# A change to a kernel

A Trainium2 kernel in raw Bass. Each change is traced through the code before it is run; then its result is given, and at the end why.

## The inputs

From the reference program:

~~~python
kernel_name = 'mk_decoder_postln_d4_seqx_r4_945b3a'
~~~

The reference program's inputs, by name, type and shape:

~~~text
x: float32 [16, 128, 256]
ctx_1024: float32 [16, 128, 256]
L0_attn_qkv_w: float32 [256, 768]
L0_attn_qkv_b: float32 [768]
L0_attn_out_w: float32 [256, 256]
L0_attn_out_b: float32 [256]
L0_attn_proj: float32 [16, 16, 64]
L0_xattn_Wq: float32 [256, 256]
L0_xattn_Wk: float32 [256, 256]
L0_xattn_Wv: float32 [256, 256]
L0_ffn_ln1_w: float32 [256]
L0_ffn_ln1_b: float32 [256]
L0_ffn_in_proj_w: float32 [768, 256]
L0_ffn_in_proj_b: float32 [768]
L0_ffn_out_proj_w: float32 [256, 256]
L0_ffn_out_proj_b: float32 [256]
L0_ffn_ln2_w: float32 [256]
L0_ffn_ln2_b: float32 [256]
L0_ffn_router_w: float32 [8, 256]
L0_ffn_w1: float32 [8, 256, 512]
L0_ffn_w2: float32 [8, 512, 256]
L1_attn_norm_w: float32 [256]
L1_attn_Wq: float32 [256, 256]
L1_attn_Wk: float32 [256, 128]
L1_attn_Wv: float32 [256, 128]
L1_attn_Wo: float32 [256, 256]
L1_attn_gate: float32 []
L1_attn_log_temperature: float32 []
L1_xattn_w: float32 [1, 1, 256]
L1_xattn_u: float32 [1, 1, 256]
L1_ffn_wr: float32 [256]
L1_ffn_br: float32 []
L1_ffn_W1: float32 [8, 256, 1024]
L1_ffn_b1: float32 [8, 1024]
L1_ffn_W2: float32 [8, 1024, 256]
L1_ffn_b2: float32 [8, 256]
L2_attn_qkv_w: float32 [256, 768]
L2_attn_c1: float32 []
L2_attn_c2: float32 []
L2_attn_conv1_w: float32 [4, 1, 3]
L2_attn_gn_g: float32 [4]
L2_attn_gn_b: float32 [4]
L2_attn_conv2_w: float32 [1, 4, 3]
L2_attn_conv2_b: float32 [1]
L2_attn_ch_w1: float32 [256, 64]
L2_attn_ch_b1: float32 [64]
L2_attn_ch_w2: float32 [64, 256]
L2_attn_ch_b2: float32 [256]
L2_attn_proj_w: float32 [256, 256]
L2_attn_proj_b: float32 [256]
L2_xattn_Wq: float32 [256, 256]
L2_xattn_bq: float32 [256]
L2_xattn_Wk: float32 [256, 256]
L2_xattn_bk: float32 [256]
L2_xattn_Wv: float32 [256, 256]
L2_xattn_bv: float32 [256]
L2_xattn_Wo: float32 [256, 256]
L2_xattn_bo: float32 [256]
L2_ffn_router_w: float32 [8, 256]
L2_ffn_router_bias: float32 [8]
L2_ffn_sw1: float32 [256, 512]
L2_ffn_sw3: float32 [256, 512]
L2_ffn_sw2: float32 [512, 256]
L2_ffn_ew1: float32 [8, 256, 256]
L2_ffn_ew2: float32 [8, 256, 256]
L3_attn_in_proj_w: float32 [1024, 256]
L3_attn_conv_w: float32 [512, 1, 4]
L3_attn_conv_b: float32 [512]
L3_attn_x_proj_w: float32 [544, 512]
L3_attn_dt_proj_w: float32 [512, 512]
L3_attn_dt_proj_b: float32 [512]
L3_attn_A_log: float32 [512, 16]
L3_attn_D: float32 [512]
L3_attn_out_proj_w: float32 [256, 512]
L3_ffn_k0: bool [512, 1024]
L3_ffn_k1: bool [1024, 1024]
L3_ffn_k2: bool [1024, 256]
L3_ffn_s0: float32 []
L3_ffn_s1: float32 []
L3_ffn_s2: float32 []
~~~

## The kernel

This version passes the check below. Parts that the changes do not touch are left out, as marked.

~~~python
from contextlib import ExitStack
import concourse.bass as bass
from concourse import mybir
F32 = mybir.dt.float32
BF16 = mybir.dt.bfloat16
I32 = mybir.dt.int32
U8 = mybir.dt.uint8
ALU = mybir.AluOpType
ACT = mybir.ActivationFunctionType
AX_X = mybir.AxisListType.X
P = 128
NB = 4
D = 256
FT = D // P
T = NB * P
NH, DH = 16, 16
# ... lines 17 to 23 left out
GROUPS = 4
ROWS = SEQUENCES * P
# ... lines 26 to 30 left out
class Chain:
    def __init__(self, eng, sem):
        self.eng, self.sem, self.n = eng, sem, 0
    def step(self, ins):
        self.n += 1
        ins.then_inc(self.sem, 1)
# ... lines 37 to 41 left out
class Net:
    def __init__(self, nc, cx, params, cols, consts):
        self.nc, self.cx, self.params, self.cols = nc, cx, params, cols
        def sb(name, shape, dt=F32):
            return cx.enter_context(nc.sbuf_tensor(name, shape, dt))
        self.x_all = sb("x_tokens", [P, SEQUENCES, D])
        self.xT_all = sb("x_features", [P, GROUPS, FT, T])
# ... lines 49 to 52 left out
        self.var = sb("ln_var_eps", [P, NB])
        self.rvar = sb("ln_inverse_var", [P, NB])
        self.rstd = sb("ln_rstd", [P, NB])
        self.spare = sb("table_load_output", [P, 8])
        self.table_loads = 0
        self.turn_next = False
        self.ident = sb("identity", [P, P])
# ... lines 60 to 65 left out
        self.before = sb("earlier_expert", [P, EXPERTS * EXPERTS])
# ... lines 67 to 71 left out
        self.w_room = [sb(f"weights{i}", [P, n]) for i, n in enumerate(cols["room"])]
        self.psum = cx.enter_context(nc.psum_tensor("bank", [P, 8, 512], F32))
        self.banks = [self.psum[:, i, :] for i in range(8)]
# ... lines 75 to 94 left out
        room, at = PLACES[sub]
# ... lines 96 to 102 left out
def seq(b):
    return slice(b * P, (b + 1) * P)
def transposes(pe, net, src, banks, done, src_ready=None, before=0):
# ... lines 106 to 115 left out
        mm = pe.matmul(out, w[:, f, m * P:(m + 1) * P], src[:, f, :], start=start and f == 0,
                       stop=stop and f == k - 1)
# ... lines 118 to 121 left out
        mm = pe.matmul(out, srcT[:, f, seq(b)], w[:, f, :], start=start and f == 0,
                       stop=stop and f == k - 1)
# ... lines 124 to 126 left out
class Finish:
    def __init__(self, net, signals, banks=(0, 1)):
        self.net, self.banks = net, banks
        self.var_ready, self.rstd_ready, self.x_ready, self.xT_in_psum = signals
    def run_dve(self, dve, chain, add, g=0):
        net, nc = self.net, self.net.nc
# ... lines 133 to 139 left out
        nc.vector.reciprocal(net.rvar[:], net.var[:]).then_inc(self.var_ready, 1)
        dve.wait_ge(self.rstd_ready, g + 1)
        for b in range(NB):
            nc.vector.tensor_scalar(net.x[:, b, :], net.r[:, b, :], net.mv[:, b, 0:1],
                                    net.rstd[:, b:b + 1], ALU.subtract, ALU.mult).then_inc(self.x_ready, 1)
# ... lines 145 to 147 left out
    def run_act(self, act, g=0):
        net, nc = self.net, self.net.nc
        if g == 0:
            load_table(net, ACT.Sqrt)
        act.wait_ge(self.var_ready, g + 1)
        nc.scalar.activation(net.rstd[:], net.rvar[:], ACT.Sqrt).then_inc(self.rstd_ready, 1)
        if net.turn_next:
            act.wait_ge(self.xT_in_psum, 2 * g + 1)
            nc.scalar.copy(net.xT[:, 0, :], net.banks[self.banks[0]][:]).then_inc(net.xT_taken, 1)
    def run_pe(self, pe, g=0):
        net = self.net
        if net.turn_next:
            if g:
                pe.wait_ge(net.xT_taken, 2 * g)
            transposes(pe, net, net.x, self.banks, self.xT_in_psum, self.x_ready, NB * g)
def load_table(net, func):
    net.table_loads += 1
    at = net.table_loads % 8
    net.nc.scalar.activation(net.spare[:, at:at + 1], net.ident[:, 0:1], func)
def aggregate_dve(net, chain):
    nc = net.nc
    for b in range(NB):
        chain.step(nc.vector.bn_aggr(net.mv[:, b, :], net.stats[:, b, :]))
    chain.settle()
    chain(nc.vector.tensor_scalar(net.var[:], net.mv[:, :, 1], EPS, None, ALU.add))
def inverse_root_dve(net, chain, out, of, room):
    nc = net.nc
# ... lines 175 to 178 left out
        chain(nc.vector.scalar_tensor_tensor(out=room, in0=room, scalar=-0.5, in1=of, op0=ALU.mult, op1=ALU.mult))
        chain(nc.vector.scalar_tensor_tensor(out=out, in0=room, scalar=1.5, in1=out, op0=ALU.add, op1=ALU.mult))
class Norms:
    def __init__(self, net, sb, name, rstd_ready):
        self.net, self.rstd_ready = net, rstd_ready
        self.stats, self.mv = sb(name + "_stats", [P, SEQUENCES, 6]), sb(name + "_mean_var", [P, SEQUENCES, 2])
        self.var, self.rstd, self.room = (sb(name + n, [P, SEQUENCES]) for n in ("_var", "_rstd", "_room"))
# ... lines 186 to 188 left out
        nc, of = self.net.nc, slice(NB * g, NB * (g + 1))
# ... lines 190 to 196 left out
    def normalise(self, engine, wait, n, out, src, done):
        wait(self.rstd_ready, n // NB + 1)
        engine.tensor_scalar(out, src, self.mv[:, n, 0:1], self.rstd[:, n:n + 1], ALU.subtract,
                             ALU.mult).then_inc(done, 1)
class Heads16:
    SIDE = (5, 6, 7)
    STEPS = SEQUENCES + 5
    def __init__(self, net, sub, signals, masked, scale, first, pieces, by_act, steps=STEPS):
        self.STEPS = steps
        self.net, self.masked, self.scale, self.first, self.pieces = net, masked, scale, first, pieces
# ... lines 207 to 211 left out
        self.number = {p: n for n, p in enumerate(order)}
# ... lines 213 to 234 left out
    def bank(self, name):
        return self.net.banks[self.SIDE[self.number[name] % 3]]
# ... lines 237 to 254 left out
        net, done = self.net, 0
# ... lines 256 to 310 left out
    def run_act(self, act, take, rest=None):
# ... lines 312 to 335 left out
    def run_dve(self, dve, chain, take, rest, between=None):
        net, nc = self.net, self.net.nc
# ... lines 338 to 372 left out
def project_beside(k):
    g, b = divmod(k, NB)
    first = [("v", 0, 0), ("v", 0, 1)] if k == 0 else []
# ... lines 376 to 379 left out
FIRST_PIECES = [(kind, 0, m) for kind in "kq" for m in range(4)]
# ... lines 381 to 392 left out
        mm = pe.matmul(out[0:EXPERTS, :], router[:, f, :], xT[:, f, :], start=f == 0, stop=f == FT - 1)
# ... lines 394 to 396 left out
        mm = pe.transpose(out[:, b * EXPERTS:(b + 1) * EXPERTS], rows[0:EXPERTS, seq(b)],
                          net.ident[0:EXPERTS, 0:EXPERTS])
# ... lines 399 to 401 left out
    kind, of = (("x", g - 2), ("c", g - 1), ("y", g - 1), ("", -1))[b]
# ... lines 403 to 405 left out
class Wkv:
    UNITS, PIECES = GROUPS * FT, 4
    def __init__(self, net, sb):
        self.net = net
# ... lines 410 to 418 left out
    def by_seq(self, ap):
        return ap.rearrange("p (b t) -> p b t", b=NB)
# ... lines 421 to 462 left out
        mult = self.decays[:, n % FT, :]
# ... lines 464 to 472 left out
    def piece_dve(self, dve, chain, n, i):
        nc, f, at = self.net.nc, n % FT, n - self.units[0]
# ... lines 475 to 481 left out
        elif i == 2:
            dve.wait_ge(self.scanned, 4 * (at + 1))
            for k, own in enumerate((self.ekv, self.ek)):
                total = self.scans[:, k, :, 0:P]
# ... lines 486 to 503 left out
        self.net, self.banks, self.by_act = net, banks, by_act
        self.filled, self.taken_act, self.taken_dve = signals
        self.number = {p: n for n, p in enumerate(order)}
# ... lines 507 to 510 left out
    def bank(self, name):
        return self.net.banks[self.banks[self.number[name] % len(self.banks)]]
# ... lines 513 to 537 left out
    def beside(k):
        of = (("x", (k - 8) // 2), ("y", (k - 4) // 2)) if k % 2 == 0 else (("v", k // 2 + 1), ("c", (k - 3) // 2))
        return [p for p in of if 0 <= p[1] < PAIRS]
# ... lines 541 to 555 left out
        side = Pieces(net, (5, 6, 7), sig[12:15], order, lambda name: name[0] in ("qk", "c", "x"))
# ... lines 557 to 559 left out
        last = NB * (GROUPS - 1)
# ... lines 561 to 637 left out
                def turn(n):
                    pe.wait_ge(copied, n + 1)
                    for t in range(4):
                        mm = pe.transpose(ctxT[:, seq(t)], slots_sb[n % 2][:, t, :], net.ident[:])
                    mm.then_inc(turned, 1)
# ... lines 643 to 786 left out
        added, rstd_ready, x_ready, dve_steps = sig[14:18]
# ... lines 788 to 796 left out
        last = NB * (GROUPS - 1)
# ... lines 798 to 831 left out
                def rest(k):
                    if k:
                        wkv.exp_act(act, k)
# ... lines 835 to 842 left out
                def rest(k):
                    wkv.pieces_dve(dve, chain, k)
                    n = k - 2
                    if 0 <= n < SEQUENCES:
                        dve.wait_ge(added, n + 1)
                        norms.take(chain, n, net.x_all[:, n, :])
                        if n % NB == NB - 1:
                            norms.root(chain, n // NB)
# ... lines 851 to 874 left out
        h_root, h_ready, xb_ready, x1_ready, base_ready, rstd_ready, x_ready, dve_steps = sig[14:22]
# ... lines 876 to 884 left out
        first = [("h", 0, 0), ("h", 0, 1)] + FIRST_PIECES + [("h", 1, 0), ("h", 1, 1)]
# ... lines 886 to 888 left out
        mx, total = sb("logit_max", [P, SEQUENCES]), sb("exp_sum", [P, SEQUENCES])
# ... lines 890 to 892 left out
        before, after = Norms(net, sb, "h", h_root), Norms(net, sb, "x", rstd_ready)
        cT = tiles(net.r[:].rearrange("p b d -> p (b d)"), FT)
        normed = net.normed_all
        last = NB * (GROUPS - 1)
# ... lines 897 to 903 left out
                def turn(out, src, g, f):
                    for b in range(NB):
                        mm = pe.transpose(out[:, seq(b)], src[:, b, f * P:(f + 1) * P], net.ident[:])
                    return mm
# ... lines 908 to 954 left out
                def rest(k):
                    for g in routed_in(k - 1, "shift"):
                        act.wait_ge(shifted_ready, g + 1)
                        nc.scalar.activation(prob[:], prob[:], ACT.Exp).then_inc(weighed, 1)
# ... lines 959 to 1094 left out
class Routing:
    def __init__(self, net, sb, name, top_k):
        self.net, self.top_k, self.cols = net, top_k, EXPERT_COLS[name]
# ... lines 1098 to 1109 left out
        self.expert, self.first, self.row = (sb(n, [P, self.tiles]) for n in ("tile_expert", "tile_first", "tile_row"))
# ... lines 1111 to 1131 left out
        mm = pe.matmul(bank[:, 0:n], self.net.ones[:], flat(self.sofar[:, of, :]), start=False, stop=True)
# ... lines 1133 to 1135 left out
    def take_dve(self, bank, of):
        nc, m = self.net.nc, of.stop - of.start
        ins = nc.vector.tensor_tensor(self.rank[:, of, :],
# ... lines 1139 to 1145 left out
        tt = nc.vector.tensor_tensor
# ... lines 1147 to 1160 left out
        tt = nc.vector.tensor_tensor
# ... lines 1162 to 1168 left out
        net, nc = self.net, self.net.nc
        tt, ts = nc.vector.tensor_tensor, nc.vector.tensor_scalar
# ... lines 1171 to 1178 left out
        number = net.tile_no[:, 0:self.tiles]
# ... lines 1180 to 1192 left out
        net, nc = self.net, self.net.nc
# ... lines 1194 to 1201 left out
class Sparse:
    XT, HIDDEN, OUT = (0, 1), (2, 3, 4, 7), (5, 6)
    def __init__(self, net, sub, name, signals, routing, n_hidden, func, rooms, scale=None, bias=False):
        top_k = routing.top_k
        self.net, self.name, self.top_k, self.n, self.func = net, name, top_k, n_hidden, func
        self.rooms, self.x_rooms, self.scale, self.bias = rooms, min(rooms, 4), scale, bias
# ... lines 1208 to 1217 left out
        room = sb("tile_weights", [P, max(rooms * self.cols, top_k * SEQUENCES * D)])
# ... lines 1219 to 1228 left out
        at = 2 * self.n * D + m
        return self.w[t % self.rooms][:, at:at + 1]
    def b2(self, t):
        at = 2 * self.n * D + self.n
# ... lines 1233 to 1236 left out
        net = self.net
# ... lines 1238 to 1274 left out
        net, nc = self.net, self.net.nc
        self.wait_stored(pool)
        net.rows_landed = [n + 16 * NB * self.top_k for n in net.rows_landed]
# ... lines 1278 to 1284 left out
        net, units = self.net, self.n // 2
        per_xT = 1 if self.scale is None else 2
        def turn(t):
            pe.wait_ge(self.x_loaded[t % self.x_rooms], 16 * (t // self.x_rooms + 1))
            if t >= 2:
                pe.wait_ge(self.xT_ready, per_xT * (t - 1))
            for f in range(FT):
                for j in range(2):
                    at = f * TILE + j * P
                    mm = pe.transpose(net.banks[self.XT[t % 2]][:, at:at + P],
                                      self.xt[t % self.x_rooms][:, j, f * P:(f + 1) * P], net.ident[:])
            mm.then_inc(self.xT_in_psum, 1)
# ... lines 1297 to 1325 left out
        net, units = self.net, self.n // 2
# ... lines 1327 to 1340 left out
    def run_dve(self, dve):
        net, nc = self.net, self.net.nc
# ... lines 1343 to 1355 left out
        for t in range(self.tiles):
# ... lines 1357 to 1362 left out
            if self.bias:
                ins = nc.vector.tensor_tensor(self.y[t % 2][:], bank,
# ... lines 1365 to 1369 left out
        net, nc = self.net, self.net.nc
# ... lines 1371 to 1384 left out
        self.net, self.slot_no, self.weight, self.rows = net, slot_no, weight, rows
# ... lines 1386 to 1391 left out
        net, nc = self.net, self.net.nc
# ... lines 1393 to 1413 left out
        self.net = net
        room = net.ctx_room[1][:].rearrange("p b d -> p (b d)")
        self.slot_no = [room[:, k * SEQUENCES:(k + 1) * SEQUENCES].bitcast(I32) for k in range(2)]
        self.weight = [room[:, k * SEQUENCES:(k + 1) * SEQUENCES] for k in range(2, 4)]
        at = 4 * SEQUENCES
# ... lines 1419 to 1479 left out
    net.homes = homes
# ... lines 1481 to 1487 left out
        self.net, self.rstd_ready = net, rstd_ready
# ... lines 1489 to 1491 left out
        self.var, self.rstd, self.room, self.shift = (sb("turn_" + n, [P, rounds, 4 * NB])
                                                      for n in ("var", "rstd", "room", "shift"))
# ... lines 1494 to 1530 left out
def l1_attn(net, prefetch):
# ... lines 1532 to 1534 left out
    with ExitStack() as sub:
# ... lines 1536 to 1567 left out
        SUMS, CT, WKV, Y = A, A[0:2], A[2:4], A[2:4]
        def x_of(g):
            return net.x_all[:, NB * g:NB * (g + 1), :]
# ... lines 1571 to 1751 left out
                def normalise(g, i, kind, done):
                    turns.wait(act, i)
                    for b in range(NB):
                        nc.scalar.activation(x_of(g)[:, b, :], x_of(g)[:, b, :], ACT.Identity,
                                             scale=turns.scale(i, kind, b),
                                             bias=turns.bias(i, kind, b)).then_inc(done, 1)
# ... lines 1758 to 1844 left out
                def residual(g):
                    for b in range(NB):
                        dve.wait_ge(y_ready, NB * g + PAIR_DONE[b])
                        x = x_of(g)[:, b, :]
                        stt(out=x, in0=x, scalar=2.0, in1=half(net, Y, b), op0=ALU.mult,
                            op1=ALU.add).then_inc(r_ready, 1)
                        dve.wait_ge(r_ready, NB * g + b + 1)
                        turns.take(chain, g + 1, turns.LN1, b, x)
# ... lines 1853 to 1970 left out
def l2_attn(net, prefetch):
# ... lines 1972 to 1975 left out
    ROWS = slice(0, CT_)
# ... lines 1977 to 2160 left out
def l2_xattn(net, prefetch):
# ... lines 2162 to 2164 left out
    with ExitStack() as sub:
        sig = net.signals(18)
        xb_ready, rstd_ready, x_ready, dve_steps = sig[14:]
# ... lines 2168 to 2172 left out
        x_all, last = net.x_all, NB * (GROUPS - 1)
        with nc.Block() as block:
# ... lines 2175 to 2178 left out
            def _(pe):
                pe.wait_ge(net.ready["l2_xattn"], 16)
                def turn(out, src, f):
                    for b in range(NB):
                        mm = pe.transpose(out[:, seq(b)], src[:, b, f * P:(f + 1) * P], net.ident[:])
                    return mm
# ... lines 2185 to 2206 left out
            def _(act):
                load_table(net, ACT.Exp)
                act.wait_ge(net.ready["l2_xattn"], 16)
                def take(src, kind, g, i):
                    if kind == "k":
                        return nc.scalar.activation(heads.kT[g % 2][:, i, :], src, ACT.Identity,
                                                    bias=w["bk"][:, i:i + 1])
                    if kind == "q":
                        return nc.scalar.activation(heads.qT[g % 2][:, i, :], src, ACT.Identity,
                                                    bias=w["bq"][:, i:i + 1])
# ... lines 2217 to 2219 left out
            def _(dve):
                chain = Chain(dve, dve_steps)
                dve.wait_ge(net.ready["l2_xattn"], 16)
                def take(src, kind, g, i):
                    if kind == "v":
                        bias = w["bv"].rearrange("p (h d) -> p h d", h=NH).unsqueeze(1)
# ... lines 2226 to 2233 left out
                def rest(k):
                    g, b = divmod(k, NB)
                    if b == 2 and 1 <= g <= GROUPS:
                        dve.wait_ge(heads.taken_dve, heads.dve_upto[heads.number["y", g - 1, 1]])
                        for n in range(NB * (g - 1), NB * g):
                            norms.take(chain, n, x_all[:, n, :])
                        norms.root(chain, g - 1)
                    if b == 2 and g == GROUPS:
                        dve.wait_ge(x_ready, last)
                        for n in range(last, SEQUENCES):
                            norms.normalise(nc.vector, dve.wait_ge, n, x_all[:, n, :], x_all[:, n, :], x_ready)
# ... lines 2245 to 2260 left out
def l2_ffn(net, prefetch):
# ... lines 2262 to 2264 left out
    with ExitStack() as sub:
# ... lines 2266 to 2275 left out
        total, usable, spare = (sb(n, [P, SEQUENCES]) for n in ("gate_sum", "usable", "spare"))
# ... lines 2277 to 2284 left out
        with nc.Block() as block:
# ... lines 2286 to 2341 left out
            def _(dve):
# ... lines 2343 to 2383 left out
                nc.vector.engine_nop().then_inc(table_ready, 1)
# ... lines 2385 to 2395 left out
                route.scatter_pool(pool, net.x_all, every)
    net.end_sublayer()
DI, STATES, TAPS = 512, 16, 4
DT_ = DI // P
# ... lines 2400 to 2420 stand in the diff
    def __init__(self, net, signals):
        self.net, (self.in_psum, self.steps) = net, signals
        room, at = PLACES["l3_attn"]
        w = {}
# ... lines 2425 to 2430 left out
    def run_pe(self, pe):
        pe.wait_ge(self.net.ready["l3_attn"], 16)
# ... lines 2433 to 2437 left out
    def run_act(self, act):
# ... lines 2439 to 2442 left out
        for k in range(DT_ * TAPS):
            net.nc.scalar.activation(self.taps[:, k, :], net.ident[:], ACT.Copy,
                                     scale=self.conv_w[:, k:k + 1]).then_inc(self.steps, 1)
        act.wait_ge(self.steps, DT_ + DT_ * TAPS)
def l3_attn(net, prefetch):
# ... lines 2448 to 2452 left out
    total = GROUPS * UNITS
    with ExitStack() as sub:
        sb = net.scratch(sub)
        u = [sb(f"conv_silu{i}", [P, DT_, T]) for i in range(3)]
        zs = sb("silu_z", [P, DT_, T])
        dt = sb("step", [P, DT_, T])
        dtu = sb("step_times_input", [P, DT_, T])
        ex, positive = sb("exp_minus_abs", [P, DT_, T]), sb("positive_part", [P, DT_, T])
        c_row = sb("c_rows", [P, STATES, T])
        ring = [sb(f"ring{i}", [P, 2, T]) for i in range(4)]
        PARTS = 6 * STATES
# ... lines 2464 to 2466 left out
        bc = [sb(f"b_and_c_parts{i}", [PARTS, T], BF16) for i in range(2)]
        pick = sb("pick_row", [PARTS, 2 * STATES], BF16)
        a = sb("minus_exp_a_log", [P, DT_ * STATES])
        spare = net.w_room[1 - PLACES["l3_attn"][0]]
        x_in = tiles(spare[:, 0:DT_ * T], DT_)
        one_ex = [spare[:, (DT_ + i) * T:(DT_ + i + 1) * T] for i in range(2)]
        SUMS, DECAY, SIDE, B_ROW = (0, 1), (2, 3), (4, 5), (6, 7)
        (filled, taken, part_ready, rest_ready, a_ready, tables_ready, u_ready, z_ready,
         bc_ready, ex_ready, lost_ready, positive_ready, log_ready, dt_ready, dtu_ready, b_in_psum, drive_ready,
         decay_ready, state_ready, out_ready, summed, y_taken, yz_ready, r_ready, var_ready, rstd_ready, x_ready,
         dve_steps, act_steps, c_stored, *c_loaded) = net.signals(38)
        C_SIGNALS = len(c_loaded)
        arrived = net.signals(39)[38]
        weights_of_step = StepWeights(net, net.signals(41)[39:])
# ... lines 2481 to 2487 stand in the diff
        rows_ = 2 * STATES
        def by_seq(ap):
            return ap.rearrange("p (b t) -> p b t", b=NB)
        def x_of(g):
            return net.x_all[:, g * NB:(g + 1) * NB, :]
        def gate_by_z(engine, wait, g, m):
            wait(z_ready, g + 1)
            wait(y_taken, DT_ * (g + 1))
            engine.tensor_tensor(u[g % 3][:, m, :], u[g % 3][:, m, :], zs[:, m, :], ALU.mult).then_inc(yz_ready, 1)
        def normalise(engine, wait, g, b):
            wait(rstd_ready, g + 1)
            engine.tensor_scalar(x_of(g)[:, b, :], net.r[:, b, :], net.mv[:, b, 0:1], net.rstd[:, b:b + 1],
                                 ALU.subtract, ALU.mult).then_inc(x_ready, 1)
        def wait_c(engine, n):
            engine.wait_ge(c_loaded[n % C_SIGNALS], 16 * (n // C_SIGNALS + 1))
        with nc.Block() as block:
            @block.tensor
            def _(pe):
                pe.wait_ge(net.ready["l3_attn"], 16)
                def side(*name):
                    n = number[name] = len(number)
                    if n >= 2:
# ... lines 2510 to 2515 stand in the diff
                def convolve(g, m):
                    pe.wait_ge(taken, number["in", g, m] + 1)
                    out = by_seq(side("conv", g, m)[:])
                    for back in range(TAPS):
                        mm = pe.matmul(out[:, :, back:], taps[:, m, TAPS - 1 - back, :],
                                       by_seq(x_in[:, m, :])[:, :, 0:P - back], start=back == 0, stop=True,
# ... lines 2522 to 2530 stand in the diff
                def step_project(g, m):
                    project(pe, side("step", g, m)[:], w_step, u[g % 3], m).then_inc(filled, 1)
                def y_project(g, i):
                    pe.wait_ge(yz_ready, DT_ * (g + 1))
                    out = side("y", g, i)
# ... lines 2536 to 2544 stand in the diff
                def spread_out(out, g, col):
                    pe.wait_ge(bc_ready, g + 1)
                    return pe.matmul(out[:], pick[:, col:col + 1].broadcast_to([PARTS, P]), bc[g % 2][:],
                                     start=True, stop=True)
# ... lines 2549 to 2561 left out
                def beside(n):
                    kind, g, i = side_work(n) or (None, 0, 0)
                    if kind == "y":
                        y_project(g, i)
                    elif kind == "bc":
                        bc_project(g)
                    elif kind == "step":
                        step_project(g, i)
                    elif kind == "z":
                        z_project(g, i)
                    elif kind == "in":
                        in_project(g, i)
                    elif kind == "conv":
# ... lines 2575 to 2615 stand in the diff
                for f in range(FT):
                    turn(GROUPS - 1, f)
            @block.scalar
            def _(act):
                chain = Chain(act, act_steps)
                act.wait_ge(net.ready["l3_attn"], 16)
                def bank(*name):
                    n = number[name]
                    act.wait_ge(filled, n + 1)
                    return net.banks[SIDE[n % 2]]
                def take_in(g, m):
                    nc.scalar.copy(x_in[:, m, :], bank("in", g, m)[:]).then_inc(taken, 1)
                def take_z(g, m):
                    if g:
                        act.wait_ge(yz_ready, DT_ * g)
                    nc.scalar.copy(zs[:, m, :], bank("z", g, m)[:]).then_inc(taken, 1)
                def take_conv(g, m):
                    nc.scalar.activation(u[g % 3][:, m, :], bank("conv", g, m)[:], ACT.Identity,
                                         bias=w["conv_b"][:, m:m + 1]).then_inc(taken, 1)
# ... lines 2635 to 2642 left out
                def middle_part(g):
                    act.wait_ge(rest_ready, 2 * g + 1)
                    nc.scalar.copy(part[:], bc_rest[1]).then_inc(part_ready, 1)
                    chain.step(nc.scalar.copy(bc[g % 2][rows_:2 * rows_, :], bc_rest[1]))
                def low_part(g):
                    act.wait_ge(rest_ready, 2 * g + 2)
                    chain.settle()
                    nc.scalar.copy(bc[g % 2][2 * rows_:3 * rows_, :], bc_rest[0]).then_inc(bc_ready, 1)
                def take_step(g, m):
                    n = DT_ * g + m
                    if g:
                        act.wait_ge(dt_ready, n - DT_ + 1)
                    if n >= 2:
                        act.wait_ge(positive_ready, n - 1)
                    src = bank("step", g, m)[:]
                    chain(nc.scalar.activation(ex[:, m, :], src, ACT.Abs, bias=w["dt_b"][:, m:m + 1]))
                    nc.scalar.activation(positive[:, m, :], src, ACT.Relu,
                                         bias=w["dt_b"][:, m:m + 1]).then_inc(taken, 1)
                    chain(nc.scalar.activation(ex[:, m, :], ex[:, m, :], ACT.Exp, scale=-1.0))
                    chain(nc.scalar.activation(one_ex[m % 2], ex[:, m, :], ACT.Identity, bias=1.0))
                    nc.scalar.activation(one_ex[m % 2], one_ex[m % 2], ACT.Identity, bias=-1.0).then_inc(ex_ready, 1)
                def take_y(g, i):
                    if g:
# ... lines 2666 to 2680 stand in the diff
                def root(g):
                    act.wait_ge(var_ready, g + 1)
                    nc.scalar.activation(net.rstd[:], net.rvar[:], ACT.Sqrt).then_inc(rstd_ready, 1)
                def decay(n):
                    g, half_, s = n // UNITS, n % UNITS // STATES, n % STATES
                    for j in range(2):
                        m = 2 * half_ + j
                        act.wait_ge(dt_ready, DT_ * g + m + 1)
                        if n:
                            act.wait_ge(state_ready, 2 * n + j - 1)
                        nc.scalar.activation(by_seq(net.banks[DECAY[j]][:])[:, :, 1:],
                                             by_seq(dt[:, m, :])[:, :, 1:], ACT.Exp,
                                             scale=a[:, m * STATES + s:m * STATES + s + 1]).then_inc(decay_ready, 1)
                def take_side(n):
# ... lines 2695 to 2697 left out
                    elif kind == "bc":
                        take_bc(g)
                    elif kind == "step":
                        take_step(g, i)
                    elif kind == "z":
                        take_z(g, i)
                    elif kind == "in":
                        take_in(g, i)
                    elif kind == "conv":
# ... lines 2707 to 2764 stand in the diff
                root(GROUPS - 1)
                for f in range(FT):
                    take_turned(GROUPS - 1, f)
            @block.vector
            def _(dve):
# ... lines 2770 to 2775 left out
                        stt(out=u[g % 3][:, m, :], in0=u[g % 3][:, m, :], scalar=w["d"][:, m:m + 1],
                            in1=net.banks[SUMS[j]][:], op0=ALU.mult, op1=ALU.add).then_inc(y_taken, 1)
                def statistics(g):
                    for b in range(NB):
                        dve.wait_ge(r_ready, 2 * g + b // 2 + 1)
# ... lines 2781 to 2787 stand in the diff
                    dve.wait_ge(dtu_ready, DT_ * g + 2 * half_ + 2)
                    if n >= 4:
                        dve.wait_ge(summed, n - 3)
                    tt(ring[n % 4][:], dtu[:, 2 * half_:2 * half_ + 2, :],
                       net.banks[B_ROW[n % 2]][:].unsqueeze(1).broadcast_to([P, 2, T]),
# ... lines 2793 to 2799 left out
                dve.wait_ge(net.ready["l3_attn"], 16)
                for k in range(3):
                    chain.step(nc.vector.tensor_copy(pick[rows_ * k:rows_ * (k + 1), :], net.ident[0:rows_, 0:rows_]))
                def arrive(g):
                    for b in range(NB):
                        n = NB * g + b
                        arrival.sum_dve(dve, chain, net.r[:, b, :], base[:, n, :], n, lambda r: chain.step(
                            nc.vector.bn_stats(net.stats[:, b, :], r)))
                    chain.settle()
                    aggregate_dve(net, chain)
                    inverse_root_dve(net, chain, net.rstd[:], net.var[:], net.rvar[:])
# ... lines 2811 to 2823 stand in the diff
                    if at == 1 and g >= 1:
                        gate_sums(g - 1, 1)
                    if at == 17:
                        gate_sums(g, 0)
                    if at == 18 and g >= 1:
# ... lines 2829 to 2833 left out
                for b in range(NB):
                    normalise(nc.vector, dve.wait_ge, GROUPS - 1, b)
            @block.gpsimd
            def _(pool):
                tt = nc.gpsimd.tensor_tensor
                def lost_part(g, m):
                    pool.wait_ge(ex_ready, DT_ * g + m + 1)
                    tt(one_ex[m % 2], one_ex[m % 2], ex[:, m, :], ALU.subtract).then_inc(lost_ready, 1)
                def positive_part(g, m):
                    pool.wait_ge(lost_ready, DT_ * g + m + 1)
                    tt(positive[:, m, :], positive[:, m, :], one_ex[m % 2], ALU.subtract).then_inc(positive_ready, 1)
                def step(g, m):
                    pool.wait_ge(log_ready, g + 1)
                    pool.wait_ge(positive_ready, DT_ * g + m + 1)
                    if g:
                        pool.wait_ge(decay_ready, 2 * ((g - 1) * UNITS + STATES * (m // 2 + 1)))
                    tt(dt[:, m, :], ex[:, m, :], positive[:, m, :], ALU.add).then_inc(dt_ready, 1)
                def step_times_input(g, m):
                    pool.wait_ge(dt_ready, DT_ * g + m + 1)
                    if g:
                        pool.wait_ge(drive_ready, (g - 1) * UNITS + STATES * (m // 2 + 1))
                    tt(dtu[:, m, :], dt[:, m, :], u[g % 3][:, m, :], ALU.mult).then_inc(dtu_ready, 1)
                def rest(g, k):
                    pool.wait_ge(taken, number["bc", g, 0] + 1)
                    pool.wait_ge(part_ready, 2 * g + k + 1)
                    if k:
                        pool.wait_ge(rest_ready, 2 * g + 1)
                        pool.wait_ge(c_stored, 16 * (g + 1))
                    tt(bc_rest[1 - k], bc_rest[k], bc[g % 2][0:rows_, :] if k == 0 else part[:],
                       ALU.subtract).then_inc(rest_ready, 1)
                def residual(g, i):
                    pool.wait_ge(taken, number["y", g, i] + 1)
                    tt(net.r[:, 2 * i:2 * i + 2, :], net.r[:, 2 * i:2 * i + 2, :],
                       x_of(g)[:, 2 * i:2 * i + 2, :], ALU.add).then_inc(r_ready, 1)
                def hold(g):
# ... lines 2869 to 2882 stand in the diff
                    if n % UNITS < STATES:
# ... lines 2884 to 2910 stand in the diff
            def _(sp):
                sp.wait_ge(arrived, SEQUENCES)
                prefetch(sp)
                for g in range(GROUPS):
                    sp.wait_ge(taken, number["bc", g, 0] + 1)
# ... lines 2916 to 2970 left out
def l3_ffn(net, prefetch):
    nc = net.nc
    w = net.weights("l3_ffn")
    with ExitStack() as sub:
        sb = net.scratch(sub)
        scale = sb("scales", [P, 2])
# ... lines 2977 to 2983 left out
        rest = [sb(f"hidden_rest{i}", [P, T]) for i in range(3)]
# ... lines 2985 to 2995 left out
        def bank(m):
            return net.banks[(m + 4) % 8]
        LAST = 16 * GROUPS
        with nc.Block() as block:
# ... lines 3000 to 3006 left out
            def _(pe):
# ... lines 3008 to 3010 left out
                def first(g):
# ... lines 3012 to 3021 left out
                def second(g):
# ... lines 3023 to 3058 left out
            def _(act):
# ... lines 3060 to 3067 left out
                for n in range(LAST):
# ... lines 3069 to 3077 left out
                    nc.scalar.activation(full[n % 3][:], bank(m)[:], ACT.Relu,
                                         scale=scale[:, n // 8 % 2:n // 8 % 2 + 1]).then_inc(full_ready, 1)
# ... lines 3080 to 3084 left out
            def _(dve):
# ... lines 3086 to 3111 left out
                def output(g):
                    net.use(g)
                    def add(b):
                        dve.wait_ge(y_ready, NB * g + PAIR_DONE[b])
                        ins = nc.vector.scalar_tensor_tensor(
# ... lines 3117 to 3162 left out
SUBLAYERS = ["l0_attn", "l0_xattn", "l0_ffn_attention", "l0_ffn_experts", "l1_attn", "l1_ffn",
             "l2_attn", "l2_xattn", "l2_ffn", "l3_attn", "l3_xattn", "l3_ffn"]
PLACES = {"l0_attn": (0, 0), "l0_xattn": (1, 0), "l0_ffn_attention": (0, 0), "l0_ffn_experts": (1, 0),
# ... lines 3166 to 3171 left out
def decoder(nc, x, ctx, out, params, cols, consts):
    with ExitStack() as cx:
# ... lines 3174 to 3181 left out
        net.ready = {s: cx.enter_context(nc.semaphore(f"{s}_weights_ready")) for s in SUBLAYERS}
# ... lines 3183 to 3478 left out
~~~

## The check

Each version is built for the chip and then run in the instruction-level simulator with its race detector on. The run must end, and the outputs must be finite and agree with the reference within bounds. A version can fail by a data race, a semaphore race, a deadlock, NaN or inf, wrong values, a read of memory that it has not written, or a refusal by the build. The simulator fills memory that was never written with NaN and refuses most reads of bytes that still belong to an earlier tile. The race detector takes semaphore waits and drains, with what follows from them, as order. Queue order serves between TensorE's matmuls and transposes, except in the row-tile case below; on another engine it does not order a compute instruction's write after an earlier compute instruction's read, whatever the distance. It also counts as data races, when nothing orders them, two engines on one PSUM bank and 32-partition quadrant, reads included; two matmuls from different row tiles of one tiling mode into one bank and quadrant; and two Pool instructions in which different Q7 cores both read or both write the same 16 partitions, the cores being counted from each operand's start partition. A wait on an engine's compute instruction covers its earlier compute instructions. Most reads of SBUF or PSUM bytes last written under another tensor's name are refused, padding included.

## Change 1, to the kernel above

~~~diff
--- before.py
+++ after.py
@@ -2400,21 +2400,26 @@
 UNITS = 2 * STATES
 def side_work(u):
     g, n = divmod(u, UNITS)
-    nxt, second = g + 1, g + 2
-    if n in (9, 11) and g >= 1:
-        return "y", g - 1, (n - 9) // 2
-    if n == 3 and nxt < GROUPS:
-        return "bc", nxt, 0
-    if n in (4, 6, 8, 10) and nxt < GROUPS:
-        return "step", nxt, (n - 4) // 2
-    if 12 <= n < 16:
-        return "z", g, n - 12
-    if 16 <= n < 20 and second < GROUPS:
-        return "in", second, n - 16
-    if n in (20, 22, 24, 26) and second < GROUPS:
-        return "conv", second, (n - 20) // 2
-    if n in (28, 30) and g >= 1:
-        return "turn", g - 1, (n - 28) // 2
+    nxt, last = g + 1, g - 1
+    if nxt < GROUPS:
+        if n < 4:
+            return "in", nxt, n
+        if n in (4, 6, 8, 10):
+            return "conv", nxt, (n - 4) // 2
+        if n == 15:
+            return "bc", nxt, 0
+        if n in (16, 18, 20, 22):
+            return "step", nxt, (n - 16) // 2
+    if 24 <= n < 28:
+        return "z", g, n - 24
+    if g == 0:
+        return {12: ("new", 2, 0), 13: ("new", 2, 1), 29: ("new", 3, 0), 31: ("new", 3, 1)}.get(n)
+    if n in (12, 13):
+        return "y", last, n - 12
+    if g >= 2 and n in (14, 17):
+        return "turn", g - 2, (n - 14) // 3
+    if g == GROUPS - 1 and n in (28, 30):
+        return "turn", last, (n - 28) // 2
     return None
 class StepWeights:
     BANKS = (2, 3, 4, 7)
@@ -2481,7 +2486,7 @@
         base = tiles(net.xT_all[:].rearrange("p g f t -> p (g f t)"), SEQUENCES)
         def rows_of(k, n):
             g, b = divmod(n, NB)
-            room = ring[g][:] if k else (zs, u[2])[g // 2][:, 2 * (g % 2):2 * (g % 2) + 2, :]
+            room = ring[2 * g + k][:] if g < 2 else (zs, u[2])[g - 2][:, 2 * k:2 * k + 2, :]
             return room.rearrange("p m t -> p (m t)")[:, b * D:(b + 1) * D]
         arrival = Arrival(net, *kept_for_arrival(net), rows_of)
         number = {}
@@ -2510,6 +2515,8 @@
                         pe.wait_ge(taken, n - 1)
                     return net.banks[SIDE[n % 2]]
                 def in_project(g, m):
+                    if m == 0:
+                        pe.wait_ge(taken, number["new", g, FT - 1] + 1)
                     project(pe, side("in", g, m)[:], w_in, net.xT_all[:, g, :, :], m).then_inc(filled, 1)
                 def z_project(g, m):
                     project(pe, side("z", g, m)[:], w_in, net.xT_all[:, g, :, :], DT_ + m).then_inc(filled, 1)
@@ -2522,9 +2529,9 @@
                                        skip_group_check=True)
                     mm.then_inc(filled, 1)
                 def bc_project(g):
-                    pe.wait_ge(u_ready, g + 1)
                     out = side("bc", g, 0)
                     for k in range(DT_):
+                        pe.wait_ge(u_ready, DT_ * g + k + 1)
                         mm = pe.matmul(out[0:2 * STATES, :], w_bc[:, k, :], u[g % 3][:, k, :],
                                        start=k == 0, stop=k == DT_ - 1)
                     mm.then_inc(filled, 1)
@@ -2536,9 +2543,9 @@
                     for b in (2 * i, 2 * i + 1):
                         mm = project_tokens(pe, out[:, (b % 2) * D:(b % 2 + 1) * D], u[g % 3], b, w_out)
                     mm.then_inc(filled, 1)
-                def turn(g, f):
-                    pe.wait_ge(x_ready, NB * (g + 1))
-                    out = side("turn", g, f)
+                def turn(g, f, kind="turn", ready=x_ready):
+                    pe.wait_ge(ready, NB * (g + 1))
+                    out = side(kind, g, f)
                     for b in range(NB):
                         mm = pe.transpose(out[:, seq(b)], x_of(g)[:, b, f * P:(f + 1) * P], net.ident[:])
                     mm.then_inc(filled, 1)
@@ -2575,41 +2582,30 @@
                         convolve(g, i)
                     elif kind == "turn":
                         turn(g, i)
-                def turn_new(g):
-                    pe.wait_ge(arrived, NB * (g + 1))
-                    for f in range(FT):
-                        out = side("new", g, f)
-                        for b in range(NB):
-                            mm = pe.transpose(out[:, seq(b)], x_of(g)[:, b, f * P:(f + 1) * P], net.ident[:])
-                        mm.then_inc(filled, 1)
+                    elif kind == "new":
+                        turn(g, i, "new", arrived)
                 weights_of_step.run_pe(pe)
                 pe.wait_ge(weights_of_step.steps, DT_ + DT_ * TAPS)
-                turn_new(0)
-                pe.wait_ge(taken, number["new", 0, FT - 1] + 1)
+                for f in range(FT):
+                    turn(0, f, "new", arrived)
                 for m in range(DT_):
                     in_project(0, m)
                 for m in range(DT_):
                     convolve(0, m)
-                turn_new(1)
-                pe.wait_ge(taken, number["new", 1, FT - 1] + 1)
-                for m in range(DT_):
-                    in_project(1, m)
-                turn_new(2)
+                for f in range(FT):
+                    turn(1, f, "new", arrived)
                 bc_project(0)
                 for m in range(DT_):
                     step_project(0, m)
-                turn_new(3)
                 pe.wait_ge(tables_ready, 1)
                 for n in range(2):
                     spread_b(n)
-                for m in range(DT_):
-                    convolve(1, m)
                 for n in range(total):
                     if n + 2 < total:
                         spread_b(n + 2)
+                    beside(n)
                     if n:
                         add_up(n - 1)
-                    beside(n)
                 add_up(total - 1)
                 for i in range(2):
                     y_project(GROUPS - 1, i)
@@ -2666,15 +2662,24 @@
                         act.wait_ge(x_ready, NB * g)
                     nc.scalar.copy(net.r[:, 2 * i:2 * i + 2, :].rearrange("p b d -> p (b d)"),
                                    bank("y", g, i)[:]).then_inc(taken, 1)
-                def take_turned(g, f):
-                    nc.scalar.copy(net.xT_all[:, g, f, :], bank("turn", g, f)[:]).then_inc(taken, 1)
-                def logarithm(g):
-                    act.wait_ge(ex_ready, DT_ * (g + 1))
-                    act.wait_ge(lost_ready, DT_ * (g + 1))
-                    nc.scalar.activation(ex[:], ex[:], ACT.Ln, bias=1.0).then_inc(log_ready, 1)
-                def silu_u(g):
-                    act.wait_ge(taken, number["conv", g, DT_ - 1] + 1)
-                    nc.scalar.activation(u[g % 3][:], u[g % 3][:], ACT.Silu).then_inc(u_ready, 1)
+                def take_turned(g, f, kind="turn"):
+                    if kind == "new":
+                        act.wait_ge(arrived, NB * (g + 1))
+                    nc.scalar.copy(net.xT_all[:, g, f, :], bank(kind, g, f)[:]).then_inc(taken, 1)
+                def logarithm(g, first=0, end=DT_):
+                    act.wait_ge(ex_ready, DT_ * g + end)
+                    act.wait_ge(lost_ready, DT_ * g + end)
+                    nc.scalar.activation(ex[:, first:end, :], ex[:, first:end, :], ACT.Ln,
+                                         bias=1.0).then_inc(log_ready, end - first)
+                def silu_u(g, first=0, end=DT_):
+                    act.wait_ge(taken, number["conv", g, end - 1] + 1)
+                    nc.scalar.activation(u[g % 3][:, first:end, :], u[g % 3][:, first:end, :],
+                                         ACT.Silu).then_inc(u_ready, end - first)
+                def root_by_log(g):
+                    act.wait_ge(var_ready, g + 1)
+                    chain(nc.scalar.activation(net.rvar[:], net.var[:], ACT.Ln))
+                def end_root_by_log():
+                    nc.scalar.activation(net.rstd[:], net.rvar[:], ACT.Exp, scale=-0.5).then_inc(rstd_ready, 1)
                 def silu_z(g):
                     act.wait_ge(taken, number["z", g, DT_ - 1] + 1)
                     nc.scalar.activation(zs[:], zs[:], ACT.Silu).then_inc(z_ready, 1)
@@ -2707,58 +2712,58 @@
                         take_conv(g, i)
                     elif kind == "turn":
                         take_turned(g, i)
-                def take_new(g):
-                    act.wait_ge(arrived, NB * (g + 1))
-                    for f in range(FT):
-                        nc.scalar.copy(net.xT_all[:, g, f, :], bank("new", g, f)[:]).then_inc(taken, 1)
+                    elif kind == "new":
+                        take_turned(g, i, "new")
                 weights_of_step.run_act(act)
                 chain(nc.scalar.activation(a[:], w["a_log"], ACT.Exp))
                 nc.scalar.mul(a[:], a[:], -1.0).then_inc(a_ready, 1)
-                take_new(0)
+                load_table(net, ACT.Silu)
+                for f in range(FT):
+                    take_turned(0, f, "new")
                 for m in range(DT_):
                     take_in(0, m)
                 for m in range(DT_):
                     take_conv(0, m)
-                silu_u(0)
-                take_new(1)
-                for m in range(DT_):
-                    take_in(1, m)
-                take_new(2)
+                    silu_u(0, m, m + 1)
+                for f in range(FT):
+                    take_turned(1, f, "new")
+                load_table(net, ACT.Exp)
                 take_bc(0)
                 take_step(0, 0)
                 middle_part(0)
                 take_step(0, 1)
                 low_part(0)
-                take_step(0, 2)
-                take_step(0, 3)
-                take_new(3)
-                logarithm(0)
+                load_table(net, ACT.Ln)
+                logarithm(0, 0, 2)
                 act.wait_ge(a_ready, 1)
                 act.wait_ge(tables_ready, 1)
                 for n in range(total):
                     g, at = divmod(n, UNITS)
                     decay(n)
                     if n < 2:
-                        take_conv(1, 2 * n)
-                        take_conv(1, 2 * n + 1)
-                    if at == 1:
+                        take_step(0, 2 + n)
+                    if n == 6:
+                        logarithm(0, 2, DT_)
+                    if at == 1 and g >= 1:
+                        silu_z(g - 1)
+                    if at == 13 and g + 1 < GROUPS:
+                        silu_u(g + 1)
+                    if n >= 2:
+                        take_side(n - 2)
+                    if at == 19 and g + 1 < GROUPS:
+                        middle_part(g + 1)
+                    if at == 22 and g + 1 < GROUPS:
+                        low_part(g + 1)
+                    if at == 26 and g + 1 < GROUPS:
+                        logarithm(g + 1)
                         if g >= 1:
-                            silu_z(g - 1)
-                        if g + 1 < GROUPS:
-                            silu_u(g + 1)
-                    if n >= 3:
-                        take_side(n - 3)
-                    if at == 9 and g + 1 < GROUPS:
-                        middle_part(g + 1)
-                    if at == 12 and g + 1 < GROUPS:
-                        low_part(g + 1)
-                    if at == 18 and g + 1 < GROUPS:
-                        logarithm(g + 1)
-                    if at == 21 and g >= 1:
+                            root_by_log(g - 1)
+                            end_root_by_log()
+                    if at == 20 and g == GROUPS - 1:
                         root(g - 1)
                     if n == total - 2:
                         silu_z(GROUPS - 1)
-                for n in range(total - 3, total):
+                for n in range(total - 2, total):
                     take_side(n)
                 for i in range(2):
                     take_y(GROUPS - 1, i)
@@ -2781,7 +2786,9 @@
                         chain.step(nc.vector.bn_stats(net.stats[:, b, :], net.r[:, b, :]))
                     chain.settle()
                     aggregate_dve(net, chain)
-                    nc.vector.reciprocal(net.rvar[:], net.var[:]).then_inc(var_ready, 1)
+                    if g >= GROUPS - 2:
+                        chain(nc.vector.reciprocal(net.rvar[:], net.var[:]))
+                    nc.vector.engine_nop().then_inc(var_ready, 1)
                 def unit(n):
                     g, half_ = n // UNITS, n % UNITS // STATES
                     dve.wait_ge(b_in_psum, n + 1)
@@ -2811,13 +2818,22 @@
                     for b in range(NB):
                         ts(x_of(g)[:, b, :], net.r[:, b, :], net.mv[:, b, 0:1], net.rstd[:, b:b + 1], ALU.subtract,
                            ALU.mult).then_inc(arrived, 1)
-                dve.wait_ge(weights_of_step.steps, DT_)
-                for j in range(2):
-                    chain(nc.vector.memset(by_seq(net.banks[DECAY[j]][:])[:, :, 0], 0.0))
-                nc.vector.engine_nop().then_inc(tables_ready, 1)
+                def first_steps():
+                    of = slice(0, 2)
+                    dve.wait_ge(log_ready, 2)
+                    dve.wait_ge(positive_ready, 2)
+                    tt(dt[:, of, :], ex[:, of, :], positive[:, of, :], ALU.add).then_inc(dt_ready, 2)
+                    dve.wait_ge(dt_ready, 2)
+                    tt(dtu[:, of, :], dt[:, of, :], u[0][:, of, :], ALU.mult).then_inc(dtu_ready, 2)
                 for g in range(GROUPS):
                     arrive(g)
                     dve.wait_ge(arrived, NB * (g + 1))
+                    if g == 0:
+                        dve.wait_ge(weights_of_step.steps, DT_)
+                        for j in range(2):
+                            chain(nc.vector.memset(by_seq(net.banks[DECAY[j]][:])[:, :, 0], 0.0))
+                        nc.vector.engine_nop().then_inc(tables_ready, 1)
+                first_steps()
                 for n in range(total):
                     g, at = divmod(n, UNITS)
                     unit(n)
@@ -2869,14 +2885,10 @@
                     if g >= 2:
                         pool.wait_ge(arrived, NB * (g - 1))
                 arrival.run_pool(hold)
-                for m in range(DT_):
-                    if m < 2:
-                        rest(0, m)
+                for m in range(2):
+                    rest(0, m)
                     lost_part(0, m)
                     positive_part(0, m)
-                for m in range(2):
-                    step(0, m)
-                    step_times_input(0, m)
                 for n in range(total):
                     g, at = divmod(n, UNITS)
                     pool.wait_ge(state_ready, 2 * n + 2)
@@ -2884,27 +2896,38 @@
                         wait_c(pool, g * STATES + n % STATES)
                     tt(ring[n % 4][:], ring[n % 4][:],
                        c_row[:, n % STATES, :].unsqueeze(1).broadcast_to([P, 2, T]), ALU.mult).then_inc(out_ready, 1)
-                    if at < 2:
+                    if g == 0:
+                        if at in (1, 3):
+                            lost_part(0, 2 + at // 2)
+                        elif at in (2, 4):
+                            positive_part(0, 1 + at // 2)
+                        elif at in (8, 9):
+                            step(0, at - 6)
+                        elif at in (10, 11):
+                            step_times_input(0, at - 8)
+                    elif at < 2:
                         step(g, 2 + at)
                     elif at < 4:
                         step_times_input(g, at)
-                    elif at < 8 and g >= 1:
+                    elif at < 8:
                         gate_by_z(nc.gpsimd, pool.wait_ge, g - 1, at - 4)
+                    elif at < 12 and g >= 2:
+                        normalise(nc.gpsimd, pool.wait_ge, g - 2, at - 8)
                     if g + 1 < GROUPS:
-                        if at in (7, 11):
-                            rest(g + 1, (at - 7) // 4)
-                        if 8 <= at < 16 and at % 2 == 0:
-                            lost_part(g + 1, (at - 8) // 2)
-                        if 8 <= at < 16 and at % 2 == 1:
-                            positive_part(g + 1, (at - 9) // 2)
-                        if at in (20, 21):
-                            step(g + 1, at - 20)
-                        if at in (22, 23):
-                            step_times_input(g + 1, at - 22)
-                    if at in (16, 17) and g >= 1:
-                        residual(g - 1, at - 16)
-                    if 24 <= at < 28 and g >= 1:
-                        normalise(nc.gpsimd, pool.wait_ge, g - 1, at - 24)
+                        if at in (18, 20):
+                            rest(g + 1, (at - 18) // 2)
+                        if at in (19, 21, 23, 25):
+                            lost_part(g + 1, (at - 19) // 2)
+                        if at in (20, 22, 24, 26):
+                            positive_part(g + 1, (at - 20) // 2)
+                        if at in (27, 28):
+                            step(g + 1, at - 27)
+                        if at in (29, 30):
+                            step_times_input(g + 1, at - 29)
+                    elif 22 <= at < 26:
+                        normalise(nc.gpsimd, pool.wait_ge, g - 1, at - 22)
+                    if at in (15, 16) and g >= 1:
+                        residual(g - 1, at - 15)
                 for i in range(2):
                     residual(GROUPS - 1, i)
             @block.sync
~~~

### Trace

1. The diff, hunk by hunk.
 - `side_work`: new schedule of side jobs over 32 units per group.
 - `rows_of`: arrival rows move to `ring[2*g+k]` for g<2, and halves of `zs`/`u[2]` for g=2,3.
 - `in_project`: waits on `taken` of "new".
 - `bc_project`: `u_ready` now counts chunks.
 - `turn`: takes a kind and a semaphore, replacing `turn_new`.
 - PE main: `beside(n)` moves before `add_up(n-1)`; group 1's projection and convolution move into the loop.
 - ACT helpers: `logarithm` and `silu_u` over ranges with increments of `end-first`; `root_by_log`, `end_root_by_log`.
 - ACT main: three `load_table` calls (Silu, Exp, Ln), new positions.
 - DVE: `var_ready` on a nop, `first_steps`, DECAY memset after `arrive(0)`.
 - Pool: new positions of `lost_part`, `positive_part`, `step`, `rest`, `residual`, `normalise`.

2. `side_work` by hand. Group 0: in(1) at 0-3, conv(1) at 4,6,8,10, new(2) at 12,13, bc(1) at 15, step(1) at 16,18,20,22, z(0) at 24-27, new(3) at 29,31. Group 2: in(3), conv(3), y(1) at 12,13, turn(0) at 14,17, bc(3) at 15. Group 3: y(2) at 12,13, turn(1) at 14,17, z(3) at 24-27, turn(2) at 28,30. Each job appears once. ACT takes job n-2 in iteration n and 126,127 after the loop, so numbers and takes keep one order: new0 0-1, in0 2-5, conv0 6-9, new1 10-11, bc0 12, step0 13-16, then the loop.

3. `rows_of`: each room is 2*512 = 1024 floats and NB*D = 1024, so it fits. All four rings are filled now; does `unit(0)` overwrite one still read? DVE waits `arrived` to 16 before the units, which covers its reads. `zs` is first written by ACT in iteration 26 and `u[2]` by conv(2) in group 1, both behind `state_ready`. `base` shares `xT_all`; group g's base is exactly `xT_all[:, g]`, and "new" takes wait `arrived >= NB*(g+1)`. Closed.

4. Can the new PE order hang? At n, PE has added up through n-2, so `summed` is n-1. ACT iteration n needs units through n-1, and unit n-1 needs `summed >= n-4` and B row n-1, spread already. A side job at n needs at most the take of the job at n-2. bc at 15 needs `silu_u` at ACT 13; conv's last job is at 10, taken at ACT 12. y at 12 needs `gate_by_z` at Pool 4-7. No cycle among these.

5. `x_in` and `u` reuse. `take_in(1,m)` waits `filled`, which PE raises after conv(0), so x_in is free. conv(g+1) writes `u[(g+1)%3]`, last held by g-2, whose y was projected in group g-1 at 12,13 and precedes it on `filled`.

6. `step` keeps `pool.wait_ge(log_ready, g + 1)` although `log_ready` now counts to 4 per group. Is step(0,2) ordered after `logarithm(0, 2, DT_)`? The logarithm sits in ACT iteration 6; Pool at 8 has waited `state_ready >= 18`, which follows decay(8), later on ACT. For g=1, the logarithm is in iteration 26 and Pool's step at 27 follows decay(27). The weak count is covered by the chain, given that the scan waits on `decay_ready` (its lines are left out).

7. Startup. Pool: rest(0,0), lost(0,0), positive(0,0), rest(0,1), lost(0,1), positive(0,1). ACT: bc, step 0, `middle_part`, step 1, `low_part`, then `logarithm(0, 0, 2)` with `ex_ready` 2 and `lost_ready` 2. DVE `first_steps` brings `dt_ready` and `dtu_ready` to 2, which decay(0) and unit(0) need. `take_step(0,2)` wants `positive_ready` 1 and `take_step(0,3)` wants 2. Pool lost(0,2),(0,3) come at 1,3 and positive at 2,4, so ACT's logarithm at n=6 is served. Later increments of `dt_ready` by Pool follow `state_ready`, so no mixed race.

8. Increments of 2 and 4 on compute instructions: the Trainium skill's overview says compute semaphores increment by 1. Whether the builder refuses a larger amount is not shown; this stays a small risk.

9. Norm state. `root_by_log(0)` runs in group 1 at 26: Ln of var into rvar through `chain`, then Exp with scale -0.5, which is 1/sqrt(var). `normalise(0)` comes in group 2 at 8-11; `take_y(1)` waits `x_ready >= 4`, then residual and statistics follow, so `r`, `mv`, `var`, `rstd` are reused in order. Groups 2 and 3 get the reciprocal and `root`, matching `g >= GROUPS - 2`. `root(2)` at 20 follows residuals at 15,16 and statistics around 18. `normalise(2)` at 22-25 precedes turn(2) at 28.

10. DECAY memsets: banks 2,3 are in `StepWeights.BANKS`; DVE waits `steps >= DT_`, and `tables_ready` precedes every decay. Legal and ordered on the printed lines.

11. The added table loads. `load_table` runs `net.nc.scalar.activation(net.spare[:, at:at + 1], net.ident[:, 0:1], func)`. Slots of `spare` rotate over 8, so the three additions do not collide with each other. What values go in? `ident` is the identity used by every transpose, so column 0 holds 1.0 on partition 0 and 0.0 on partitions 1-127. Silu gives 0.73 and 0; Exp gives e and 1; the Sqrt of the old calls gives 1 and 0. All are finite.

12. `load_table(net, ACT.Ln)` has no bias, so it computes ln(1) = 0 on partition 0 and ln(0) = -inf on 127 partitions, written to `spare`. The real logarithm uses `bias=1.0`, and `root_by_log` uses var plus EPS; neither meets zero. No printed line reads `spare`, so outputs would be unharmed, but an infinity appears on the way. The instruction runs on every schedule, before `logarithm(0, 0, 2)` and before the unit loop.

13. Weighing: orderings, counts and buffers close on the printed lines; the multi-unit increments are only a possible refusal. The one certain abnormal event is -inf from the Ln warm-up over the zeros of the identity column. The forecast is a stop on a non-finite value there; it would pass only if the simulator tolerates an infinity in a scratch tile that nothing reads.

Verdict before the run: it produces NaN or inf (chance of passing: 24 in 100).

### Result

The version produced NaN or inf.

~~~text
NonfiniteError: dt.float32@identity_set:[[128, 128], [1, 1]]_acted has 127 nonfinite elements, 99.21875%
~~~

## Trying a fix

Step 12 found it: the 127 nonfinite elements of `identity_set` "acted" are ln(0) on partitions 1 to 127 of `net.ident[:, 0:1]`, 127/128 = 99.21875%, from the added `load_table(net, ACT.Ln)`. The warm-up needs positive inputs; a bias of 1.0 there alone supplies them.

~~~diff
--- before.py
+++ after.py
@@ -161,8 +161,8 @@
                 pe.wait_ge(net.xT_taken, 2 * g)
             transposes(pe, net, net.x, self.banks, self.xT_in_psum, self.x_ready, NB * g)
-def load_table(net, func):
+def load_table(net, func, **more):
     net.table_loads += 1
     at = net.table_loads % 8
-    net.nc.scalar.activation(net.spare[:, at:at + 1], net.ident[:, 0:1], func)
+    net.nc.scalar.activation(net.spare[:, at:at + 1], net.ident[:, 0:1], func, **more)
 def aggregate_dve(net, chain):
     nc = net.nc
@@ -2734,5 +2734,5 @@
                 take_step(0, 1)
                 low_part(0)
-                load_table(net, ACT.Ln)
+                load_table(net, ACT.Ln, bias=1.0)
                 logarithm(0, 0, 2)
                 act.wait_ge(a_ready, 1)
~~~

The warm-up now computes ln(2) and ln(1), both finite, with the bias form that `logarithm` already uses; every other `load_table` call is unchanged, and no wait, count or buffer moves. The first stop came before the unit loop, so a race, a deadlock or a wrong count in the new schedule may still lie behind it. The printed orderings of that schedule mostly close, which makes a pass the likelier outcome. Chance of passing: 77 in 100.

The patched version passed the check.

The run confirms the cause and that the new schedule holds under the check; the patched version was not run on a chip. The patch cures the fault: the warm-up itself computes finite values. It adds no wait and gives up neither an overlap nor a part of the change. The printed Silu, Exp and Sqrt warm-ups need no bias, and no other printed Ln warm-up needs mending. The try rests on printed lines.

## Why change 1 failed

The deciding rule comes from the check and the message: a non-finite activation result stops the run, whether or not an output uses it. The Trainium skill's ScalarE page gives func(scale * in + bias), so a bias moves the input off zero before the function is taken. Before the change, no Ln warm-up stood at this place.

On a chip likely only the checker objects (not run): the values go to `spare`, which no printed line reads, and the real logarithms use `bias=1.0` or take `net.var`, which has EPS added.

The trace in hindsight. The verdict before the run was right. Step 12 decided it, and step 11 supplied the column's contents. Step 8's doubt about increments of 2 and 4 is settled as far as the builder and simulator go, since the patched version keeps them; no run shows a chip. Step 13's doubt whether the simulator tolerates an unread infinity is settled for an activation's result: it does not. Step 6 rested on left-out scan lines, and steps 3 and 10 partly on left-out arrival and weight lines; the later pass under the check supports their orderings.

To carry over. When a change adds a dummy activation to warm a table, evaluate the new function, after its scale and bias, on every element of the dummy input, zeros included, because the check stops on a non-finite result even in scratch that nothing reads.
